# A change to a kernel

A Trainium2 kernel in raw Bass. Each change is traced through the code before it is run; then its result is given, and at the end why.

## The reference

~~~python
import numpy as np
import jax
import jax.numpy as jnp
def _softmax(x, axis=-1):
    return jax.nn.softmax(x, axis=axis)
def _gelu(x):
    return jax.nn.gelu(x, approximate=True)
def _silu(x):
    return jax.nn.silu(x)
def _sigmoid(x):
    return jax.nn.sigmoid(x)
def _layernorm(x, axis=-1, eps=1e-05):
    m = jnp.mean(x, axis=axis, keepdims=True)
    v = jnp.var(x, axis=axis, keepdims=True)
    return (x - m) / jnp.sqrt(v + eps)
def _scatter_add(tgt, idx, src, axis=0):
    return tgt.at[idx].add(src)
def _segment_sum(src, seg, n):
    return jax.ops.segment_sum(src, seg, n)
kernel_name = 'mk_adj_preln_d1_adj_r2_d2340b'
def setup_inputs(seed: int=0):
    np.random.seed(seed)
    _w = jnp.asarray
    def _rec_inputs():
        import jax
        import jax.numpy as jnp
        _gk = jax.random.key(seed)
        x = -0.0005207 + 1.001 * jax.random.normal(jax.random.fold_in(_gk, 1), (8192, 128), jnp.float32)
        _a = jax.random.bernoulli(jax.random.fold_in(_gk, 2), 0.000244141, (8192, 8192))
        _a = jnp.logical_or(_a, jnp.swapaxes(_a, -1, -2))
        _a = jnp.logical_or(_a, jnp.eye(8192, dtype=bool))
        _af = _a.astype(jnp.float32)
        _af = _af * jax.random.uniform(jax.random.fold_in(_gk, 3), (8192, 8192), jnp.float32, 0.05, 1)
        adj = _af
        return (x, adj)
    x, adj = _rec_inputs()
    def _L0_gnn_setup():
        import jax, jax.numpy as jnp
        import numpy as np
        N = 4096
        D_IN = 128
        D_OUT = 128
        key = jax.random.key(seed)
        k1, k2, k3 = jax.random.split(key, 3)
        x = jax.random.normal(k1, (N, D_IN), dtype=jnp.float32)
        adj = jax.random.uniform(k2, (N, N), dtype=jnp.float32)
        W = jax.random.normal(k3, (D_OUT, D_IN), dtype=jnp.float32) * (1.0 / np.sqrt(D_IN))
        return {'x': x, 'adj': adj, 'W': W}
    _L0_gnn_all = _L0_gnn_setup()
    _L0_gnn_in = {k: v for k, v in _L0_gnn_all.items() if k in ('W',)}
    del _L0_gnn_all
    return {'x': x, 'adj': adj, 'L0_gnn_W': _L0_gnn_in['W']}
def reference(x, adj, L0_gnn_W):
    import jax
    import jax.numpy as jnp
    def _L0_gnn_ref(x, adj, W):
        import jax, jax.numpy as jnp
        import numpy as np
        N = 4096
        D_IN = 128
        D_OUT = 128
        A_hat = adj + jnp.eye(adj.shape[0], dtype=adj.dtype)
        d_inv_sqrt = jnp.sum(A_hat, axis=1) ** (-0.5)
        A_norm = d_inv_sqrt[:, None] * A_hat * d_inv_sqrt[None, :]
        support = x @ W.T
        out = A_norm @ support
        return jax.nn.relu(out)
    h = jnp.maximum(_layernorm(x, axis=-1), 0.0)
    x = x + _L0_gnn_ref(h, adj, L0_gnn_W)
    return x
_drawn_inputs = setup_inputs
def setup_inputs(seed=0):
    import zlib
    import numpy as np
    out = dict(_drawn_inputs(seed))
    spreads = {}
    factors = {}
    for name, (base, spread) in spreads.items():
        noise = np.random.default_rng([zlib.crc32(name.encode()), seed]).standard_normal(out[name].shape)
        drawn = base * np.exp(spread * noise) if base else spread * noise
        out[name] = jnp.asarray(drawn.astype(out[name].dtype))
    for name, factor in factors.items():
        out[name] = (out[name] * factor).astype(out[name].dtype)
    return out
~~~

## The kernel

This version passes the check below. Lines that stand in the diff are not repeated here, as marked.

~~~python
import concourse.bass as bass
from concourse import mybir
from contextlib import ExitStack
F32 = mybir.dt.float32
F32R = mybir.dt.float32r
ALU = mybir.AluOpType
ACT = mybir.ActivationFunctionType
AX = mybir.AxisListType
def gnn_kernel(nc: bass.Bass, x: bass.AP, adj: bass.AP, w: bass.AP, out: bass.AP):
    P = 128
    N, D = x.shape
    B = 4
    Q = P // B
    G = 512
    NB = N // G
    NT = N // P
    R = G // P
    C = G // Q
    CELL = N // B // NB
    BAND = 2
    MOST = 4
    SLOTS = 2
    TURNS = 2
    BANKS = 5
    DVE_C = 5
    FIRST = 4
    JUNKS = 4
    XC = 4
    TX = NT // XC
# ... lines 30 to 38 stand in the diff
        return [(first + n * i // k, n * (i + 1) // k - n * i // k) for i in range(k)] if n > 0 else []
    landing = []
    far, left, again = {}, {}, {}
# ... lines 42 to 48 stand in the diff
        left[u] = []
        for v, n in split(0, u):
            left[u].append(len(landing))
            landing.append(("left", u, v, n, 0))
    for u in range(NB):
        again[u] = []
# ... lines 55 to 61 stand in the diff
    def column(s):
        column_at[s] = len(order)
        for i in range(max(0, s - BAND), s + 1):
            order.append((i, s, None))
    for s in range(NB):
        stripe_at[s] = len(order)
        own = [(s, v, m) for m in left[s] for v in range(landing[m][2], landing[m][2] + landing[m][3])]
        before = 0 if NB - 1 - s - BAND > 4 else min(FIRST, max(0, s - 1))
        order += own[:before]
        if s > 0:
            column(s - 1)
        order += own[before:]
    stripe_at[NB] = len(order)
    rest = [(u, v, m) for u in range(NB) for m in again[u] for v in range(landing[m][2], landing[m][2] + landing[m][3])]
    order += rest[:FIRST]
    column(NB - 1)
    order += rest[FIRST:]
    place = {(u, v): n for n, (u, v, m) in enumerate(order)}
    FAR_ROWS = NB - 1 - BAND
    def group(u, v):
        return u if v <= u + BAND else NB + u
    first_of, last_of = {}, {}
    for n, (u, v, m) in enumerate(order):
# ... lines 85 to 90 stand in the diff
    def combined_at(n):
        return last_final(n) + 5
    ctx = ExitStack()
    with ctx:
        def sb(name, shape, dt=F32):
            return ctx.enter_context(nc.sbuf_tensor(name, shape, dt))
        def pb(name, shape):
            return ctx.enter_context(nc.psum_tensor(name, shape, F32))
# ... lines 99 to 105 stand in the diff
        support = sb("support", [P, NT, D])
        acc = sb("acc", [D, FAR_ROWS, G])
        slot = [sb(f"slot{i}", [P, MOST * C * CELL]) for i in range(SLOTS)]
        near = [sb(f"near{i}", [P, C, 2 * CELL]) for i in range(2)]
        third = [sb(f"third{i}", [P, C, CELL]) for i in range(3)]
        adjT = [sb(f"adjT{i}", [P, R, G]) for i in range(TURNS)]
        junk = [sb(f"junk{i}", [P, G], mybir.dt.bfloat16) for i in range(JUNKS)]
# ... lines 113 to 119 stand in the diff
        stats = sb("stats", [P, NT, 6])
        mean = sb("mean", [P, NT])
        gap = sb("gap", [P, NT])
        var = sb("var", [P, NT])
        rstd = sb("rstd", [P, NT])
        shift = sb("shift", [P, NT])
        h = [acc[:, i, :].rearrange("p (r d) -> p r d", d=D) for i in range(2)]
        hT = [acc[:, 2 + i, :] for i in range(2)]
        last_a = near[0][:].rearrange("p c j -> p (c j)")
        fin = [last_a[:, i * G:(i + 1) * G] for i in range(2)]
        y = [last_a[:, (2 + i) * G:(3 + i) * G].rearrange("p (r d) -> p r d", d=D) for i in range(2)]
        xin = [last_a[:, (4 + i) * G:(5 + i) * G].rearrange("p (r d) -> p r d", d=D) for i in range(2)]
# ... lines 132 to 140 stand in the diff
        ld_third = [sem(f"ld_third{i}") for i in range(3)]
        stats_chain, stats_ok, var_ok, rstd_ok = sem("stats_chain"), sem("stats_ok"), sem("var_ok"), sem("rstd_ok")
# ... lines 143 to 148 stand in the diff
        t_done, used, kept_acc = sem("t_done"), sem("used"), sem("kept_acc")
        fin_ok, back_done, y_sum, y_ok, o_ok = sem("fin_ok"), sem("back_done"), sem("y_sum"), sem("y_ok"), sem("o_ok")
        ld_xin = [sem(f"ld_xin{i}") for i in range(2)]
        st_out = [sem(f"st_out{i}") for i in range(2)]
        block = ctx.enter_context(nc.Block())
        def piece(m):
# ... lines 155 to 162 stand in the diff
            return third[u % 3][:]
        def kept_cells(u):
            return min(BAND + 1, NB - u)
        def load_cells(queue, quarters, m):
            kind, u, v, n, _ = landing[m]
            for b in quarters:
# ... lines 169 to 179 stand in the diff
                if kind == "again":
                    queue.wait_ge(t_done, place[u, v + n - 1] + 1)
                else:
                    queue.wait_ge(act_freed, by_act[m - SLOTS])
                if kind == "left":
                    queue.wait_ge(dve_freed, by_dve[m - SLOTS])
            if landing[m][0] == "far":
                load_far(queue, quarters, m)
            else:
                load_cells(queue, quarters, m)
        def load_kept(queue, quarters, u):
            n = min(2, NB - u)
            if u >= 2:
                queue.wait_ge(t_done, place[u - 2, u - 1] + 1)
            for b in quarters:
                queue.dma_start(near[u % 2][b * Q:(b + 1) * Q, :, :n * CELL],
                                adj_v[u, b, :, :, u * CELL:(u + n) * CELL]).then_inc(ld_near[u % 2], 16)
            if u + BAND < NB:
                if u >= 3:
                    queue.wait_ge(t_done, place[u - 3, u - 1] + 1)
                for b in quarters:
                    queue.dma_start(third[u % 3][b * Q:(b + 1) * Q, :, :],
                                    adj_v[u, b, :, :, (u + 2) * CELL:(u + 3) * CELL]).then_inc(ld_third[u % 3], 16)
        last_piece = {(far[u] + left[u])[-1]: u for u in range(NB)}
        @block.sync
        def _(sp):
            def load_xin(n):
# ... lines 207 to 218 stand in the diff
            sp.dma_start(w_sb[:], w).then_inc(ld_w, 16)
# ... lines 220 to 226 stand in the diff
                    load_kept(sp, (0, 1), last_piece[m])
            stored = 0
            for u in range(FAR_ROWS):
                for m in again[u]:
                    load_piece(sp, (0, 1), m)
                if u == 0:
                    sp.wait_ge(t_done, column_at[NB - 1] + BAND + 1)
                    load_xin(0)
                    load_xin(1)
                elif u >= 2:
                    done = NB - FAR_ROWS + u - 1
                    while stored < done:
                        store(stored)
                        stored += 1
            while stored < NB:
                store(stored)
                stored += 1
            for c in range(2):
                sp.wait_ge(st_out[c], 16 * B * NB // 2)
# ... lines 246 to 268 stand in the diff
                nc.gpsimd.tensor_tensor(rstd[:, ts], var[:, ts], power[:], ALU.pow).then_inc(rstd_ok, 1)
                pool.wait_ge(rstd_ok, q + 1)
                nc.gpsimd.tensor_tensor(shift[:, ts], mean[:, ts], rstd[:, ts], ALU.mult).then_inc(stats_ok, 1)
            for u in range(NB):
                pool.wait_ge(total_ok, u + 1)
                nc.gpsimd.tensor_tensor(dinv[:, u * R:(u + 1) * R], total[:], power[:, :R], ALU.pow).then_inc(root_ok, 1)
            for n in range(NB):
                pool.wait_ge(ld_xin[n % 2], 16 * B * (n // 2 + 1))
                if n >= 2:
                    pool.wait_ge(st_out[n % 2], 16 * B * (n // 2))
                pool.wait_ge(y_ok, n + 1)
# ... lines 280 to 286 stand in the diff
                pe.wait_ge(h_ok, R * (b + 1))
                for r in range(R):
                    ins = nc.tensor.transpose(hT_bank[b % 2][:, r * P:(r + 1) * P], h[b % 2][:, r, :], ident[:])
                ins.then_inc(hT_ps, 1)
            def h_product(b):
                pe.wait_ge(hT_ok, b + 1)
                if b >= 2:
                    pe.wait_ge(sup_ok, b - 1)
                for r in range(R):
                    ins = nc.tensor.matmul(sup_bank[b % 2][:, r * D:(r + 1) * D], hT[b % 2][:, r * P:(r + 1) * P], wT[:],
                                           start=True, stop=True)
                ins.then_inc(sup_ps, 1)
            pe.wait_ge(wT_ok, 1)
            h_transpose(0)
            for b in range(NB):
                if b + 1 < NB:
# ... lines 303 to 316 stand in the diff
                g = group(u, v)
                pe.wait_ge(t_done, n + 1)
                pe.wait_ge(s_ready, v + 1)
                if n == first_of[g] and g >= BANKS:
                    if g - BANKS < FAR_ROWS:
                        pe.wait_ge(kept_acc, g - BANKS + 1)
                    else:
                        pe.wait_ge(fin_ok, g - BANKS - FAR_ROWS + 1)
                for r in range(R):
                    ins = nc.tensor.matmul(bank[g % BANKS][:], support[:, v * R + r, :], adjT[n % TURNS][:, r, :],
                                           start=(n == first_of[g] and r == 0), stop=(n == last_of[g] and r == R - 1))
                ins.then_inc(used, 1)
            back = 0
            for s in range(NB + 1):
                end = stripe_at[s + 1] if s < NB else len(order)
                early = stripe_at[s] if s == 0 else min(column_at[s - 1], stripe_at[s] + 1)
                for n in range(stripe_at[s], early):
                    product(n)
                if s > 0:
                    fold_sums(s - 1)
                for n in range(early, end):
                    product(n)
                    if back < NB and n >= 4 + last_final(back):
                        rows_back(back)
                        back += 1
            while back < NB:
                rows_back(back)
                back += 1
        @block.scalar
        def _(act):
            def layernorm(b):
                act.wait_ge(stats_ok, b // (TX // R) + 1)
                if b >= 2:
                    act.wait_ge(hT_ps, b - 1)
                for r in range(R):
                    t = b * R + r
                    nc.scalar.activation(h[b % 2][:, r, :], support[:, t, :], ACT.Relu, bias=shift[:, t:t + 1],
                                         scale=rstd[:, t:t + 1]).then_inc(h_ok, 1)
            def next_piece(m):
# ... lines 356 to 367 stand in the diff
                n = cells.shape[2]
                for c in range(DVE_C, C):
                    at = before * (C - DVE_C) + c - DVE_C
                    if at >= JUNKS:
                        act.wait_ge(junk_done, at - JUNKS + 1)
                    nc.scalar.activation(junk[at % JUNKS][:, :n], cells[:, c, :], ACT.Copy,
                                         accum_out=part[u % 2][:, k, c:c + 1]).then_inc(junk_done, 1)
            def left_sums(m, k, before):
                act.wait_ge(ld_slot[m % SLOTS], landed[m])
                late_sums(piece(m), landing[m][1], k, before)
                act.wait_ge(junk_done, (before + 1) * (C - DVE_C))
                act.sem_inc(act_freed, 1)
                next_piece(m)
            def keep(u):
                act.wait_ge(used, last_of[u] + 1)
                nc.scalar.activation(acc[:, u, :], bank[u % BANKS][:], ACT.Copy).then_inc(kept_acc, 1)
            def relu(n):
                act.wait_ge(y_sum, n + 1)
                for r in range(R):
                    t = finals[n] * R + r
                    ins = nc.scalar.activation(y[n % 2][:, r, :], y[n % 2][:, r, :], ACT.Relu, scale=dinv[:, t:t + 1])
                ins.then_inc(y_ok, 1)
# ... lines 390 to 399 stand in the diff
                    act.wait_ge(total_ok, s - 1)
                if s == 0:
# ... lines 402 to 411 stand in the diff
                act.wait_ge(ld_near[s % 2], 16 * B * (s // 2 + 1))
                late_sums(near[s % 2][:, :, :min(2, NB - s) * CELL], s, len(left[s]), summed)
                summed += 1
                act.wait_ge(junk_done, summed * (C - DVE_C))
                act.sem_inc(act_sums, 1)
                if s >= BAND + 1:
                    keep(s - BAND - 1)
            rectified = 0
            for m in range(again[0][0] + SLOTS, len(landing)):
                kind, u, v, n, _ = landing[m - SLOTS]
                while rectified < NB and combined_at(rectified) < place[u, v + n - 1]:
                    relu(rectified)
                    rectified += 1
                load_piece(act, (2, 3), m)
            while rectified < NB:
                relu(rectified)
                rectified += 1
        @block.vector
        def _(dve):
            def row_statistics(q):
                dve.wait_ge(ld_x[q], 16 * B)
                for t in range(q * TX, (q + 1) * TX):
                    ins = nc.vector.bn_stats(stats[:, t, :], support[:, t, :])
                ins.then_inc(stats_chain, 1)
            def statistics(q):
                ts = slice(q * TX, (q + 1) * TX)
                done = q * CHAIN_X
                dve.wait_ge(stats_chain, done + 1)
                even, odd = stats[:, ts, 0:3], stats[:, ts, 3:6]
                nc.vector.tensor_tensor(mean[:, ts], even[:, :, 1], odd[:, :, 1], ALU.add).then_inc(stats_chain, 1)
                nc.vector.tensor_tensor(gap[:, ts], even[:, :, 1], odd[:, :, 1], ALU.subtract).then_inc(stats_chain, 1)
                nc.vector.tensor_tensor(var[:, ts], even[:, :, 2], odd[:, :, 2], ALU.add).then_inc(stats_chain, 1)
                dve.wait_ge(stats_chain, done + 3)
                nc.vector.tensor_scalar(mean[:, ts], mean[:, ts], -0.5, None, ALU.mult)
                nc.vector.scalar_tensor_tensor(out=gap[:, ts], in0=gap[:, ts], scalar=D / 4, in1=gap[:, ts],
                                               op0=ALU.mult, op1=ALU.mult).then_inc(stats_chain, 1)
                dve.wait_ge(stats_chain, done + 5)
                nc.vector.tensor_tensor(var[:, ts], var[:, ts], gap[:, ts], ALU.add).then_inc(stats_chain, 1)
                dve.wait_ge(stats_chain, done + CHAIN_X)
                nc.vector.tensor_scalar(var[:, ts], var[:, ts], 1 / D, EPS, ALU.mult, ALU.add).then_inc(var_ok, 1)
            def hT_out(b):
                dve.wait_ge(hT_ps, b + 1)
                if b >= 2:
                    dve.wait_ge(sup_ps, b - 1)
                nc.vector.tensor_copy(hT[b % 2], hT_bank[b % 2][:]).then_inc(hT_ok, 1)
            def support_out(b):
# ... lines 458 to 463 stand in the diff
                u, v, m = order[n]
                if n >= TURNS:
                    dve.wait_ge(used, n - TURNS + 1)
                if m is None:
                    cells = kept(u, v)
                else:
                    dve.wait_ge(ld_slot[m % SLOTS], landed[m])
# ... lines 471 to 477 stand in the diff
            def kept_sums(u):
                n = min(2, NB - u)
                dve.wait_ge(ld_near[u % 2], 16 * B * (u // 2 + 1))
                ins = early_sums(near[u % 2][:, :, :n * CELL], u, len(left[u]), DVE_C)
                if u + BAND < NB:
                    dve.wait_ge(ld_third[u % 3], 16 * B * (u // 3 + 1))
                    ins = early_sums(third[u % 3], u, len(left[u]) + 1, C)
                ins.then_inc(dve_sums, 1)
            def fold_parts(u):
                count = len(left[u]) + (2 if u + BAND < NB else 1)
# ... lines 488 to 501 stand in the diff
                    t = u * R + r
                    ins = nc.vector.tensor_scalar(support[:, t, :], support[:, t, :], dinv[:, t:t + 1], None, ALU.mult)
                ins.then_inc(s_ready, 1)
            def finish(n):
                u = finals[n]
                if n == 0:
                    dve.wait_ge(t_done, column_at[NB - 1] + BAND + 1)
                if n >= 2:
                    dve.wait_ge(back_done, n - 1)
                if n < NB - FAR_ROWS:
                    dve.wait_ge(used, last_of[u] + 1)
                    nc.vector.tensor_copy(fin[n % 2], bank[u % BANKS][:]).then_inc(fin_ok, 1)
                else:
                    dve.wait_ge(used, last_of[NB + u] + 1)
                    dve.wait_ge(kept_acc, u + 1)
                    nc.vector.tensor_tensor(fin[n % 2], bank[(NB + u) % BANKS][:], acc[:, u, :],
                                            ALU.add).then_inc(fin_ok, 1)
            def combine(n):
                u = finals[n]
                dve.wait_ge(back_done, n + 1)
                if n >= 2:
                    dve.wait_ge(o_ok, n - 1)
                nc.vector.tensor_tensor(y[n % 2], pre[n % 2][:].rearrange("p (r d) -> p r d", d=D),
                                        support[:, u * R:(u + 1) * R, :], ALU.add).then_inc(y_sum, 1)
            dve.wait_ge(wT_ps, 1)
            nc.vector.tensor_copy(wT[:], pre[0][:, :D]).then_inc(wT_ok, 1)
            for q in range(XC):
                row_statistics(q)
                statistics(q)
            for b in range(NB):
                hT_out(b)
# ... lines 533 to 539 stand in the diff
                lead = 0 if s == 0 else column_at[s - 1] - stripe_at[s]
                steps = [min(1, lead), min(2, lead), min(4, lead)]
                for n in range(stripe_at[s], end + 1):
                    at = n - stripe_at[s]
                    if s > 0:
                        if at == steps[0]:
                            fold_parts(s - 1)
                        if at == steps[1]:
                            totals(s - 1)
                        if at == steps[2]:
                            scale_support(s - 1)
                    if n < end:
                        transposes(n)
                    if s == NB and n < end:
                        if combined < finished and n >= combined_at(combined):
                            combine(combined)
                            combined += 1
                        if finished < NB and n >= 2 + last_final(finished):
                            finish(finished)
                            finished += 1
                if s < NB:
                    kept_sums(s)
            while combined < NB:
                if finished < NB:
                    finish(finished)
                    finished += 1
                combine(combined)
                combined += 1
_INS = ['x', 'adj', 'L0_gnn_W']
_OUTS = [((8192, 128), 'float32')]
def kernel(**inputs):
    import numpy as _np
    import concourse.bacc as _bacc
    from concourse import mybir as _mybir
    from concourse.bass_utils import run_bass_kernel_spmd as _run
    nc = _bacc.Bacc("TRN2", target_bir_lowering=False, num_devices=1)
    arrays, args = {}, []
    for name in _INS:
        a = _np.ascontiguousarray(inputs[name])
        arrays[f"in_{name}_dram"] = a
        args.append(nc.dram_tensor(f"in_{name}_dram", a.shape, _mybir.dt.from_np(a.dtype), kind="ExternalInput").ap())
    for i, (shape, dtype) in enumerate(_OUTS):
        dt = _mybir.dt.from_np(_np.dtype(dtype))
        args.append(nc.dram_tensor(f"out_{i}_dram", shape, dt, kind="ExternalOutput").ap())
    gnn_kernel(nc, *args)
    r = _run(nc, [arrays], core_ids=[0])
    got = tuple(r.results[0][f"out_{i}_dram"] for i in range(len(_OUTS)))
    return got[0]
~~~

## The check

Each version is built for the chip and then run in the instruction-level simulator with its race detector on. The run must end, and the outputs must be finite and agree with the reference within bounds. A version can fail by a data race, a semaphore race, a deadlock, NaN or inf, wrong values, a read of memory that it has not written, or a refusal by the build. The simulator fills memory that was never written with NaN and refuses most reads of bytes that still belong to an earlier tile. The race detector takes semaphore waits and drains, with what follows from them, as order. Queue order serves between TensorE's matmuls and transposes, except in the row-tile case below; on another engine it does not order a compute instruction's write after an earlier compute instruction's read, whatever the distance. It also counts as data races, when nothing orders them, two engines on one PSUM bank and 32-partition quadrant, reads included; two matmuls from different row tiles of one tiling mode into one bank and quadrant; and two Pool instructions in which different Q7 cores both read or both write the same 16 partitions, the cores being counted from each operand's start partition. A wait on an engine's compute instruction covers its earlier compute instructions. Most reads of SBUF or PSUM bytes last written under another tensor's name are refused, padding included.

## Change 1, to the kernel above

~~~diff
--- before.py
+++ after.py
@@ -30,9 +30,13 @@
     EPS = 1e-5
     CHAIN_X = 6
     adj_v = adj.rearrange("(bb u r) (b j) -> u b r bb j", bb=B, u=NB, b=B)
-    adj_far = adj.rearrange("(bb u r) (b j) -> u bb r b j", bb=B, u=NB, b=B)
-    x_v = x.rearrange("(b u r t) f -> b r u (t f)", b=B, u=NB, r=Q)
-    out_v = out.rearrange("(b u r t) f -> b u r (t f)", b=B, u=NB, r=Q)
+    adj_far = adj.rearrange("(bb u r) (b j) -> u r bb b j", bb=B, u=NB, b=B)
+    x_v = x.rearrange("(b t r) f -> b r t f", b=B, t=NT, r=Q)
+    out_v = out.rearrange("(b t r) f -> b r t f", b=B, t=NT, r=Q)
+    def split(first, end):
+        n = end - first
+        k = -(-n // MOST)
+        return [(first + n * i // k, n * (i + 1) // k - n * i // k) for i in range(k)] if n > 0 else []
     def split(first, end):
         n = end - first
         k = -(-n // MOST)
@@ -42,7 +46,7 @@
     for u in range(NB):
         cells = NB - 1 - u - BAND
         far[u] = []
-        per = 0 if cells <= 0 else min(B, MOST * C // (R * cells))
+        per = 0 if cells <= 0 else min(B, MOST * C // (B * cells))
         for b0 in range(0, B if per else 0, per or 1):
             far[u].append(len(landing))
             landing.append(("far", u, b0, min(per, B - b0), cells))
@@ -55,7 +59,9 @@
         for v, n in split(u + BAND + 1, NB):
             again[u].append(len(landing))
             landing.append(("again", u, v, n, 0))
-    landed = [16 * B * (m // SLOTS + 1) for m in range(len(landing))]
+    def transfers(m):
+        return 2 * landing[m][3] if landing[m][0] == "far" else B
+    landed = [16 * sum(transfers(k) for k in range(m % SLOTS, m + 1, SLOTS)) for m in range(len(landing))]
     by_act = [sum(landing[k][0] != "again" for k in range(m + 1)) for m in range(len(landing))]
     by_dve = [sum(landing[k][0] == "left" for k in range(m + 1)) for m in range(len(landing))]
     order, began, column_at, stripe_at = [], {}, {}, {}
@@ -85,6 +91,8 @@
         g = group(u, v)
         first_of.setdefault(g, n)
         last_of[g] = n
+    folded_by = [sum(2 if far[k] else 1 for k in range(u + 1)) for u in range(NB)]
+    masked_by = [sum(2 if far[k] or k == FAR_ROWS else 1 for k in range(u + 1)) for u in range(NB)]
     finals = [u for u in range(FAR_ROWS, NB)] + list(range(FAR_ROWS))
     def last_final(n):
         return last_of[finals[n] if n < NB - FAR_ROWS else NB + finals[n]]
@@ -99,7 +107,12 @@
         def sem(name):
             return ctx.enter_context(nc.semaphore(name))
         ident = sb("ident", [P, P])
-        fold = sb("fold", [P, P])
+        fold = sb("fold", [P, B, Q])
+        spread = sb("spread", [P, B, Q // R, R])
+        ones_at = sb("ones_at", [P, P])
+        few = sb("few", [P, Q])
+        block_of = sb("block_of", [P, R])
+        far_of = sb("far_of", [P, R])
         own_mask = sb("own_mask", [P, R, B])
         w_sb = sb("w_sb", [D, D])
         wT = sb("wT", [D, D])
@@ -113,7 +126,11 @@
         PIECES = max(len(left[u]) for u in range(NB)) + 2
         part = [sb(f"part{i}", [P, PIECES, C]) for i in range(2)]
         folded = sb("folded", [P, C])
-        parts_of = [sb(f"parts_of{i}", [P, R, 2 * B + 1]) for i in range(2)]
+        own_quarter = sb("own_quarter", [P, B])
+        far_sum = [sb(f"far_sum{i}", [P, B]) for i in range(2)]
+        by_block = sb("by_block", [P, R, C])
+        far_by_block = sb("far_by_block", [P, R, B])
+        sums_of = sb("sums_of", [P, R, C + B + 1])
         total = sb("total", [P, R])
         power = sb("power", [P, TX])
         dinv = sb("dinv", [P, NT])
@@ -132,9 +149,9 @@
         o = [last_a[:, (6 + i) * G:(7 + i) * G].rearrange("p (r d) -> p r d", d=D) for i in range(2)]
         bank = [pb(f"bank{i}", [P, G]) for i in range(BANKS)]
         pre = [pb(f"pre{i}", [P, G]) for i in range(2)]
-        sums_bank = pb("sums_bank", [P, C])
+        sums_bank = pb("sums_bank", [P, R * (C + B)])
         hT_bank, sup_bank = (bank[0], bank[1]), (bank[2], bank[3])
-        ld_w, ident_ok, wT_ps, wT_ok = sem("ld_w"), sem("ident_ok"), sem("wT_ps"), sem("wT_ok")
+        ld_w, ident_ok, few_ok, masks_ok, wT_ps, wT_ok = sem("ld_w"), sem("ident_ok"), sem("few_ok"), sem("masks_ok"), sem("wT_ps"), sem("wT_ok")
         ld_x = [sem(f"ld_x{i}") for i in range(XC)]
         ld_slot = [sem(f"ld_slot{i}") for i in range(SLOTS)]
         ld_near = [sem(f"ld_near{i}") for i in range(2)]
@@ -143,6 +160,7 @@
         h_ok, hT_ps, hT_ok, sup_ps, sup_ok = sem("h_ok"), sem("hT_ps"), sem("hT_ok"), sem("sup_ps"), sem("sup_ok")
         act_freed, dve_freed = sem("act_freed"), sem("dve_freed")
         act_sums, dve_sums, junk_done = sem("act_sums"), sem("dve_sums"), sem("junk_done")
+        added_ok, few_copied = sem("added_ok"), sem("few_copied")
         folded_ok, sums_ps, masked_ok, total_ok, root_ok = (
             sem("folded_ok"), sem("sums_ps"), sem("masked_ok"), sem("total_ok"), sem("root_ok"))
         s_ready = sem("s_ready")
@@ -155,8 +173,8 @@
             n = landing[m][3]
             return slot[m % SLOTS][:, :C * n * CELL].rearrange("p (c j) -> p c j", c=C)
         def far_block(m):
-            kind, u, b0, n, cells = landing[m]
-            return slot[m % SLOTS][:, :R * n * cells * CELL].rearrange("p (c k) -> p c k", c=R)
+            kind, u, bb, n, cells = landing[m]
+            return slot[m % SLOTS][:, :n * B * cells * CELL].rearrange("p (a k) -> p a k", a=n)
         def kept(u, v):
             if v <= u + 1:
                 return near[u % 2][:, :, (v - u) * CELL:(v - u + 1) * CELL]
@@ -169,11 +187,12 @@
                 queue.dma_start(piece(m)[b * Q:(b + 1) * Q, :, :],
                                 adj_v[u, b, :, :, v * CELL:(v + n) * CELL]).then_inc(ld_slot[m % SLOTS], 16)
         def load_far(queue, quarters, m):
-            kind, u, b0, n, cells = landing[m]
-            to = far_block(m).rearrange("p c (b j) -> p (c b) j", b=n)
-            for bb in quarters:
-                queue.dma_start(to[bb * Q:(bb + 1) * Q, :, :],
-                                adj_far[u, bb, :, b0:b0 + n, (NB - cells) * CELL:]).then_inc(ld_slot[m % SLOTS], 16)
+            kind, u, bb, n, cells = landing[m]
+            to = far_block(m).rearrange("p a (b j) -> p a b j", b=B)
+            b0 = quarters[0]
+            for a in range(n):
+                queue.dma_start(to[:, a, b0:b0 + 2, :],
+                                adj_far[u, :, bb + a, b0:b0 + 2, (NB - cells) * CELL:]).then_inc(ld_slot[m % SLOTS], 16)
         def load_piece(queue, quarters, m):
             if m >= SLOTS:
                 kind, u, v, n, _ = landing[m - SLOTS]
@@ -207,12 +226,12 @@
                 u = finals[n]
                 for b in range(B):
                     sp.dma_start(xin[n % 2][b * Q:(b + 1) * Q, :, :],
-                                 x_v[b, :, u, :]).then_inc(ld_xin[n % 2], 16)
+                                 x_v[b, :, u * R:(u + 1) * R, :]).then_inc(ld_xin[n % 2], 16)
             def store(n):
                 u = finals[n]
                 sp.wait_ge(o_ok, n + 1)
                 for b in range(B):
-                    sp.dma_start(out_v[b, u, :, :],
+                    sp.dma_start(out_v[b, :, u * R:(u + 1) * R, :],
                                  o[n % 2][b * Q:(b + 1) * Q, :, :]).then_inc(st_out[n % 2], 16)
                 if n + 2 < NB:
                     load_xin(n + 2)
@@ -220,7 +239,7 @@
             for q in range(XC):
                 for b in (0, 1):
                     sp.dma_start(support[b * Q:(b + 1) * Q, q * TX:(q + 1) * TX, :],
-                                 x_v[b, :, q * TX // R:(q + 1) * TX // R, :]).then_inc(ld_x[q], 16)
+                                 x_v[b, :, q * TX:(q + 1) * TX, :]).then_inc(ld_x[q], 16)
             for m in range(again[0][0]):
                 load_piece(sp, (0, 1), m)
                 if m in last_piece:
@@ -246,23 +265,26 @@
         @block.gpsimd
         def _(pool):
             nc.gpsimd.memset(ident[:], 0.0).then_inc(ident_ok, 1)
-            nc.gpsimd.memset(fold[:], 0.0).then_inc(ident_ok, 1)
-            nc.gpsimd.memset(own_mask[:], 0.0).then_inc(ident_ok, 1)
-            pool.wait_ge(ident_ok, 3)
+            nc.gpsimd.memset(power[:], -0.5).then_inc(ident_ok, 1)
+            nc.gpsimd.memset(far_of[:], 0.0).then_inc(ident_ok, 1)
+            nc.gpsimd.memset(sums_of[:], 1.0).then_inc(ident_ok, 1)
+            pool.wait_ge(ident_ok, 4)
             nc.gpsimd.affine_select(out=ident[:], in_=ident[:], compare_op=ALU.not_equal, fill=1.0, base=0,
                                     pattern=[[-1, P]], channel_multiplier=1).then_inc(ident_ok, 1)
-            for k in range(-(B - 1), B):
-                pool.wait_ge(ident_ok, 4 + k + B - 1)
-                nc.gpsimd.affine_select(out=fold[:], in_=fold[:], compare_op=ALU.not_equal, fill=1.0, base=k * Q,
-                                        pattern=[[-1, P]], channel_multiplier=1).then_inc(ident_ok, 1)
             for b in range(B):
-                pool.wait_ge(ident_ok, 11 + b)
-                nc.gpsimd.memset(own_mask[b * Q:(b + 1) * Q, :, b:b + 1], 1.0).then_inc(ident_ok, 1)
-            pool.wait_ge(ident_ok, 15)
-            for i in range(2):
-                nc.gpsimd.memset(parts_of[i][:], 1.0).then_inc(ident_ok, 1)
-            nc.gpsimd.memset(power[:], -0.5).then_inc(ident_ok, 1)
-            pool.wait_ge(ident_ok, 18)
+                nc.gpsimd.memset(far_of[b * Q:(b + 1) * Q, b:b + 1], 1.0).then_inc(ident_ok, 1)
+            def ones_where(pattern, k):
+                if k:
+                    pool.wait_ge(masks_ok, k)
+                nc.gpsimd.memset(ones_at[:], 0.0).then_inc(few_ok, 1)
+                pool.wait_ge(few_ok, 2 * k + 1)
+                nc.gpsimd.affine_select(out=ones_at[:], in_=ones_at[:], compare_op=ALU.not_equal, fill=1.0, base=0,
+                                        pattern=pattern, channel_multiplier=1).then_inc(few_ok, 1)
+            ones_where([[-1, Q], [-Q, B]], 0)
+            ones_where([[-1, Q // R], [-Q // R, C]], 1)
+            ones_where([[-Q // R, R], [-Q, B], [-1, Q // R]], 2)
+            ones_where([[-1, R], [-Q, B], [-R, Q // R]], 3)
+            pool.wait_ge(ident_ok, 9)
             for q in range(XC):
                 pool.wait_ge(var_ok, q + 1)
                 ts = slice(q * TX, (q + 1) * TX)
@@ -280,7 +302,7 @@
                 nc.gpsimd.tensor_tensor(o[n % 2], y[n % 2], xin[n % 2], ALU.add).then_inc(o_ok, 1)
         @block.tensor
         def _(pe):
-            pe.wait_ge(ident_ok, 18)
+            pe.wait_ge(ident_ok, 9)
             pe.wait_ge(ld_w, 16)
             nc.tensor.transpose(pre[0][:, :D], w_sb[:], ident[:]).then_inc(wT_ps, 1)
             def h_transpose(b):
@@ -303,14 +325,20 @@
                     h_transpose(b + 1)
                 h_product(b)
             def fold_sums(u):
-                pe.wait_ge(folded_ok, u + 1)
-                nc.tensor.matmul(sums_bank[:], fold[:], folded[:], start=True, stop=True).then_inc(sums_ps, 1)
+                pe.wait_ge(folded_ok, folded_by[u])
+                ins = nc.tensor.matmul(sums_bank[:, :R * C], spread[:].rearrange("p b g c -> p (b g c)"),
+                                       by_block[:].rearrange("p t c -> p (t c)"), start=True, stop=True)
+                if far[u]:
+                    ins = nc.tensor.matmul(sums_bank[:, R * C:], fold[:].rearrange("p b r -> p (b r)"),
+                                           far_by_block[:].rearrange("p t b -> p (t b)"), start=True, stop=True)
+                ins.then_inc(sums_ps, 1)
             def rows_back(n):
                 pe.wait_ge(fin_ok, n + 1)
                 if n >= 2:
                     pe.wait_ge(y_sum, n - 1)
-                for r in range(R):
-                    ins = nc.tensor.transpose(pre[n % 2][:, r * P:(r + 1) * P], fin[n % 2][:, r * P:(r + 1) * P], ident[:])
+                by_rows = fin[n % 2].rearrange("p (c b t g) -> p t b g c", c=R, b=B, t=R)
+                for t in range(R):
+                    ins = nc.tensor.transpose(pre[n % 2][:, t * P:(t + 1) * P], by_rows[:, t, :, :, :], ident[:])
                 ins.then_inc(back_done, 1)
             def product(n):
                 u, v, m = order[n]
@@ -356,12 +384,13 @@
                 load_piece(act, (2, 3), m + SLOTS)
                 if m + SLOTS in last_piece:
                     load_kept(act, (2, 3), last_piece[m + SLOTS])
-            def far_sums(m, k):
+            def far_sums(m):
                 u = landing[m][1]
                 act.wait_ge(ld_slot[m % SLOTS], landed[m])
-                for c in range(R):
-                    ins = nc.scalar.activation(far_block(m)[:, c, :], far_block(m)[:, c, :], ACT.Copy,
-                                               accum_out=parts_of[u % 2][:, c, B + 1 + k:B + 2 + k])
+                for a in range(landing[m][3]):
+                    bb = landing[m][2] + a
+                    ins = nc.scalar.activation(far_block(m)[:, a, :], far_block(m)[:, a, :], ACT.Copy,
+                                               accum_out=far_sum[u % 2][:, bb:bb + 1])
                 ins.then_inc(act_freed, 1)
                 next_piece(m)
             def late_sums(cells, u, k, before):
@@ -390,10 +419,10 @@
             for q in range(XC):
                 for b in (2, 3):
                     act.dma_start(support[b * Q:(b + 1) * Q, q * TX:(q + 1) * TX, :],
-                                  x_v[b, :, q * TX // R:(q + 1) * TX // R, :]).then_inc(ld_x[q], 16)
+                                  x_v[b, :, q * TX:(q + 1) * TX, :]).then_inc(ld_x[q], 16)
             for m in range(SLOTS):
                 load_piece(act, (2, 3), m)
-            act.wait_ge(ident_ok, 18)
+            act.wait_ge(ident_ok, 9)
             summed = 0
             for s in range(NB):
                 if s >= 2:
@@ -402,10 +431,10 @@
                     for b in range(NB):
                         layernorm(b)
                         if b % 4 == 3:
-                            far_sums(far[0][b // 4], b // 4)
+                            far_sums(far[0][b // 4])
                 else:
-                    for k, m in enumerate(far[s]):
-                        far_sums(m, k)
+                    for m in far[s]:
+                        far_sums(m)
                 for k, m in enumerate(left[s]):
                     left_sums(m, k, summed)
                     summed += 1
@@ -458,6 +487,29 @@
                 dve.wait_ge(sup_ps, b + 1)
                 nc.vector.tensor_copy(support[:, b * R:(b + 1) * R, :].rearrange("p a f -> p (a f)"),
                                       sup_bank[b % 2][:]).then_inc(sup_ok, 1)
+            def masks():
+                dve.wait_ge(few_ok, 2)
+                nc.vector.tensor_reduce(few[:], ones_at[:].rearrange("p (r b) -> p r b", b=B), AX.X, ALU.add).then_inc(masks_ok, 1)
+                dve.wait_ge(masks_ok, 1)
+                nc.vector.tensor_copy(fold[:], few[:].unsqueeze(1).to_broadcast([P, B, Q])).then_inc(few_copied, 1)
+                dve.wait_ge(few_ok, 4)
+                dve.wait_ge(few_copied, 1)
+                nc.vector.tensor_reduce(few[:, :Q // R], ones_at[:].rearrange("p (g k) -> p g k", k=C), AX.X,
+                                        ALU.add).then_inc(masks_ok, 1)
+                dve.wait_ge(masks_ok, 2)
+                for b in range(B):
+                    ins = nc.vector.tensor_copy(spread[:, b, :, :], few[:, :Q // R].unsqueeze(2).to_broadcast([P, Q // R, R]))
+                ins.then_inc(few_copied, 1)
+                dve.wait_ge(few_ok, 6)
+                nc.vector.tensor_reduce(block_of[:], ones_at[:].rearrange("p (t k) -> p t k", t=R), AX.X, ALU.add).then_inc(masks_ok, 1)
+                dve.wait_ge(few_ok, 8)
+                nc.vector.tensor_reduce(own_mask[:].rearrange("p c b -> p (c b)"),
+                                        ones_at[:].rearrange("p (c g) -> p c g", g=Q // R), AX.X, ALU.add).then_inc(masks_ok, 1)
+                dve.wait_ge(masks_ok, 4)
+                nc.vector.tensor_reduce(own_quarter[:], own_mask[:].rearrange("p c b -> p b c"), AX.X,
+                                        ALU.add).then_inc(masks_ok, 1)
+                dve.wait_ge(masks_ok, 5)
+                dve.wait_ge(few_copied, 2)
             def early_sums(cells, u, k, most):
                 return nc.vector.tensor_reduce(part[u % 2][:, k, :most], cells[:, :most, :], AX.X, ALU.add)
             def transposes(n):
@@ -471,7 +523,7 @@
                     off = (v - landing[m][2]) * CELL
                     cells = piece(m)[:, :, off:off + CELL]
                 nc.vector.transpose(adjT[n % TURNS][:].rearrange("p t (c i) -> p t c i", i=Q),
-                                    cells.rearrange("p c (r t) -> p t c r", t=R)).then_inc(t_done, 1)
+                                    cells.rearrange("p c (t r) -> p t c r", r=Q)).then_inc(t_done, 1)
                 if m is not None and v == landing[m][2] + landing[m][3] - 1:
                     if landing[m][0] == "left":
                         early_sums(piece(m), u, left[u].index(m), DVE_C).then_inc(dve_freed, 1)
@@ -488,14 +540,29 @@
                 dve.wait_ge(act_sums, u + 1)
                 dve.wait_ge(dve_sums, u + 1)
                 nc.vector.tensor_reduce(folded[:], part[u % 2][:, :count, :].rearrange("p k c -> p c k"),
-                                        AX.X, ALU.add).then_inc(folded_ok, 1)
+                                        AX.X, ALU.add).then_inc(added_ok, 1)
+                if far[u]:
+                    nc.vector.tensor_tensor(far_by_block[:], far_sum[u % 2][:].unsqueeze(1).to_broadcast([P, R, B]),
+                                            far_of[:].unsqueeze(2).to_broadcast([P, R, B]), ALU.mult).then_inc(folded_ok, 1)
+                dve.wait_ge(added_ok, u + 1)
+                nc.vector.tensor_tensor(by_block[:], folded[:].unsqueeze(1).to_broadcast([P, R, C]),
+                                        block_of[:].unsqueeze(2).to_broadcast([P, R, C]), ALU.mult).then_inc(folded_ok, 1)
             def totals(u):
                 dve.wait_ge(sums_ps, u + 1)
-                nc.vector.tensor_tensor(parts_of[u % 2][:, :, :B], sums_bank[:].rearrange("p (c b) -> p c b", b=B),
-                                        own_mask[:], ALU.mult).then_inc(masked_ok, 1)
-                dve.wait_ge(masked_ok, u + 1)
-                nc.vector.tensor_reduce(total[:], parts_of[u % 2][:, :, :B + 1 + len(far[u])],
-                                        AX.X, ALU.add).then_inc(total_ok, 1)
+                own = own_mask[:].rearrange("p c b -> p (c b)").unsqueeze(1).to_broadcast([P, R, C])
+                ins = nc.vector.tensor_tensor(sums_of[:, :, :C], sums_bank[:, :R * C].rearrange("p (t c) -> p t c", t=R), own,
+                                              ALU.mult)
+                if far[u]:
+                    ins.then_inc(masked_ok, 1)
+                    quarter = own_quarter[:].unsqueeze(1).to_broadcast([P, R, B])
+                    ins = nc.vector.tensor_tensor(sums_of[:, :, C:C + B], sums_bank[:, R * C:].rearrange("p (t b) -> p t b", t=R),
+                                                  quarter, ALU.mult)
+                elif u == FAR_ROWS:
+                    ins.then_inc(masked_ok, 1)
+                    ins = nc.vector.memset(sums_of[:, :, C:C + B], 0.0)
+                ins.then_inc(masked_ok, 1)
+                dve.wait_ge(masked_ok, masked_by[u])
+                nc.vector.tensor_reduce(total[:], sums_of[:], AX.X, ALU.add).then_inc(total_ok, 1)
             def scale_support(u):
                 dve.wait_ge(root_ok, u + 1)
                 for r in range(R):
@@ -533,7 +600,8 @@
                 if b > 0:
                     support_out(b - 1)
             support_out(NB - 1)
-            dve.wait_ge(ident_ok, 18)
+            masks()
+            dve.wait_ge(ident_ok, 9)
             finished = combined = 0
             for s in range(NB + 1):
                 end = stripe_at[s + 1] if s < NB else len(order)
~~~

### Trace

1. The diff in order. The layout of rows changes: `x_v`, `out_v` are re-split, `adj_far` changes only the order of its output, and `split` appears twice. `per` divides by B instead of R. `landed` sums `transfers`. `folded_by` and `masked_by` are new. The masks `fold`, `spread`, `ones_at`, `few`, `block_of`, `far_of`, `own_quarter` are new. `far_sum`, `by_block`, `far_by_block`, `sums_of` replace `parts_of`. `sums_bank` grows to [P, 48]. The semaphores `few_ok`, `masks_ok`, `added_ok`, `few_copied` are new. `load_far`, the x loads and stores, the Pool preamble, `fold_sums`, `rows_back`, `far_sums`, `masks`, the transpose pattern, `fold_parts` and `totals` are rewritten.

2. Constants: N=8192, P=128, B=4, Q=32, G=512, NB=16, NT=64, R=4, C=16, CELL=128, FAR_ROWS=13. `x_v` uses "(b t r)" with t=64, r=32, so row = b*2048 + t*32 + r. `support[b*32+r, t]` therefore holds node b*2048+t*32+r. Block v covers t=4v..4v+3, which is nodes b*2048+v*128+(t*32+r), matching column cell v of each quarter, j = t*32+r.

3. `adj_v` is "(bb u r) (b j) -> u b r bb j" with bb=4, u=16, b=4, and r is inferred as 128. `piece(m)[b*Q:(b+1)*Q, :, :]` is [32, 16, n*128]. The source at [u, b] is [128, 4, j]; 128*4 = 512 = 32*16 elements in order. If the destination is p-major, row r and bb would map to p = r//4, c = (r%4)*4+bb. A copy with equal element order is how the unchanged load works. So partition b*32+g, chunk c = t'*4+bb, holds row bb*2048+u*128+g*4+t', columns of quarter b.

4. DVE transpose: `cells` [P, 16, 128] viewed "p c (t r) -> p t c r", r=32; the output is `adjT` "p t (c i)". Each 32x32 block transposes partition g within quarter b with r. So adjT[b*32+r, t, c*32+g] = adj[row(g,c), b*2048+v*128+t*32+r]. That matches `support[:, v*R+t]` by step 2. The product bank[d, c*32+g] has c = t'*4+bb, and its row is bb*2048+u*128+g*4+t'.

5. `rows_back`: output transpose t must put node (b, t*32+r) on partition b*32+r. In-block index g*4+t' = t*32+r gives g = t*8+r//4, t' = r%4. Bank column = (t'*4+b)*32+t*8+r//4. `fin` is viewed "(c b t g)" with c=4 (t'), b=4, t=4, g=8: column = c*128+b*32+t*8+g. It is permuted to "p t b g c", so partition = b*32+g*4+c = b*32+r. This matches. The stationary or moving AP has b step 32, g step 1, c step 128 plus the partition: four dims [P,4,8,4], and the output is 128 wide in `pre`, a 512-column bank. Does a transpose accept a 4-D input? The Trainium skill's SBUF page speaks of the ISA's 4-D tensor layout, so partition plus three free dims fits. FP32 input and output agree.

6. `by_block` and `far` masks. Row sums per partition: `folded[b*32+g, c]` is the quarter-b sum of the row (g, c). The target is total[bb*32+r, t] = sum over b of folded[b*32+t*8+r//4, (r%4)*4+bb]. `block_of[p, t]` = 1 if (p%32)//8 == t. `by_block[p,t,c]` = folded*block_of. `spread[p, (b g c)]`: must be 1 when p%8 == g, g = r//4 in 0..7, with c and b free. Output partition b*32+g*4+c. The result at (m, t, c) = sum over quarters of folded[.., c] for g=m's g. `own_mask[p, c(R), b(B)]` must be 1 where c = p%4 and b = p//32, flattened c*4+b. This matches.

7. Each `ones_at` pattern. First, [[-1,Q],[-Q,B]]: ones at p = r+32b, index r*4+b; reducing over b gives few[p, r] = (p%32==r). `fold` broadcasts over B: fold[p, b, r]. Second, [[-1,8],[-8,16]]: g+8k, reduced over k with k=C=16, gives p%8==g. Third, [[-8,4],[-32,4],[-1,8]]: p=8t+32b+g, reduced over 32, gives `block_of`. Fourth, [[-1,4],[-32,4],[-4,8]]: p=c+32b+4g; reduced over g gives own_mask[p,c,b]. `own_quarter[p,b]` sums over c and is 1 for b=p//32. All these are right.

8. Far sums. `adj_far` is "(bb u r) (b j) -> u r bb b j", r=128. `to[:, a, b0:b0+2, :]` gets adj_far[u, :, bb+a, b0:b0+2, tail], shape [128, 2, cells*128]. Partition p holds row bb*2048+u*128+p. `far_sum[p, bb]` sums it; `far_by_block[p,t,b]` = far_sum[p,b]*far_of[p,t], where far_of is 1 at t = p//32. `fold` maps p%32==r to every quarter. The output at (m, t, b) = far_sum[t*32+r, b], and `own_quarter` selects b=m//32. This matches.

9. Landing sizes. u=0: cells=13, per = min(4, 64//52=1) = 1, so there are four pieces, and `far[0][b // 4]` for b=3,7,11,15 takes indices 0..3. Slot use is 4*13*128 = 6656 of 8192. u=5: cells=8, per=2, 8192 elements. u=9: cells=4, per=4. u=10: cells 3, 64//12=5, min 4. Issue counts: sync and scalar each issue n transfers, giving 2n*16; `transfers` says 2*n. `landed[m]` sums same-slot pieces. For left and again pieces the count is B=4, two per queue. These agree.

10. Is one ld_slot wait open to mixed increments? A slot's reload on each queue waits for `act_freed` or `t_done` of the former piece, whose consumer waited on the full landed count. So increments of successive pieces are not in flight together.

11. `act_freed`: the last activation of a far piece increments it once. Far activations write the block in place and `far_sum`. For piece n=4 the earlier activations lack increments, but a wait covers earlier ones.

12. `far_sum[u % 2]` reuse: ACT at stripe s rewrites what DVE read in fold_parts(s-2). ACT waits `total_ok >= s-1`, and `totals(s-2)` follows it on DVE. The guard closes it. DVE's read of far_sum: it waits `act_sums >= u+1`. `act.sem_inc(act_sums, 1)` follows `junk_done` waits. In stripe s, the far activations precede `late_sums`, whose increments come later in ACT order and are awaited by summed*(C-DVE_C). That covers them.

13. Pool preamble: `ident_ok` has 4 memsets, affine_select gives 5, four far_of memsets give 9. far_of[b*32.., b:b+1] starts at 0/32/64/96. `ones_where(k)`: k=1 waits masks_ok 1, memset few_ok 3, wait 3, select 4. k=3 waits masks_ok 3, memset 7, select 8. DVE waits 2, 4, 6, 8. `masks_ok` reaches 3 after the block_of reduce, freeing ones_at. For k=0 the wait is few_ok 1. Fine.

14. `masks` on DVE: `few` rewrite waits few_copied 1. The spread copies wait masks_ok 2; four copies, the last increments to 2. `own_quarter` waits masks_ok 4. The PE's read of fold and spread in `fold_sums(0)` follows `folded_ok`, issued after DVE waited few_copied 2. Pool deadlock: Pool is in `ones_where` before its q loop over `var_ok`. k=1 waits for masks_ok 1, produced by `masks()`. But `masks()` stands after `support_out(NB - 1)` on the DVE queue.

15. Does DVE reach `masks()` without Pool? `hT_out(0)` waits `hT_ps >= 1`; PE's `h_transpose(0)` waits `h_ok >= 4`; ACT's `layernorm(0)` waits `stats_ok >= 1`; `stats_ok` comes only from Pool's q loop, which stands after the four `ones_where` calls and `pool.wait_ge(ident_ok, 9)`. Pool's second call executes `pool.wait_ge(masks_ok, 1)` first. Is any other `masks_ok` increment printed? All are inside `masks()`, and its sole printed call is after `support_out(NB - 1)`. The cycle: Pool waits masks_ok, DVE waits hT_ps, PE waits h_ok, ACT waits stats_ok, Pool.

16. Could the diff's order mislead? The hunk shows `masks()` directly after `support_out(NB - 1)`, replacing nothing earlier, while `ones_where([[-1, Q // R], [-Q // R, C]], 1)` precedes `for q in range(XC)`. Both positions are printed, and engine queues run in order. The cycle has no timing dependence.

17. Remaining: `sums_of` is set to 1.0, so column 20 supplies the identity's one; from u=13 columns 16..19 are zeroed by DVE. masked_by counts 2 for u<13 and u=13, 1 after. The operands of `totals` read one PSUM tensor. These places raise nothing earlier than step 15.

18. The arithmetic of the new layout holds, but the wait cycle of step 15 is certain on every schedule and stands near the start, before any output. The forecast is that the run stops with Pool, DVE, PE and ACT waiting on each other.

Verdict before the run: it deadlocks (chance of passing: 3 in 100).

### Result

The version was refused by the build.

~~~text
AssertionError: matmul: the stationary operand (lhsT) lowers to [[4096, 128], [32, 4], [1, 8], [128, 4]], which must be a [K, M] pattern with exactly one free dimension (got 4 dims including the partition dim); slice or rearrange lhsT so its free dims merge (the compiler back end: "RHS AP can only have one free dimension")
  line 652, in kernel: gnn_kernel(nc, *args)
  line 303, in gnn_kernel: @block.tensor
  line 368, in _: rows_back(back)
  line 341, in rows_back: ins = nc.tensor.transpose(pre[n % 2][:, t * P:(t + 1) * P], by_rows[:, t, :, :, :], ident[:])
~~~

## Trying a fix

The message says that the stationary operand of a transpose may have one free dimension only. In `rows_back`, `by_rows[:, t, :, :, :]` lowers to steps and counts [32, 4], [1, 8], [128, 4]: b, g and c of the column c*128 + b*32 + t*8 + g. No two neighbours merge. The line `by_rows = ...` set it off; step 5 let it pass. A repair has to keep the row order and give each transpose 128 evenly stepped columns. `finish`, which writes `fin` anyway, can permute there, one t per instruction, with three free dimensions. The other printed transposes and matmuls slice or merge evenly. Behind the refusal stands the cycle of steps 14 and 15: Pool waits for `masks_ok` before its statistics, on which DVE depends before `masks()`. `masks()` has to come before `hT_out(0)`.

~~~diff
--- before.py
+++ after.py
@@ -337,7 +337,6 @@
                 if n >= 2:
                     pe.wait_ge(y_sum, n - 1)
-                by_rows = fin[n % 2].rearrange("p (c b t g) -> p t b g c", c=R, b=B, t=R)
                 for t in range(R):
-                    ins = nc.tensor.transpose(pre[n % 2][:, t * P:(t + 1) * P], by_rows[:, t, :, :, :], ident[:])
+                    ins = nc.tensor.transpose(pre[n % 2][:, t * P:(t + 1) * P], fin[n % 2][:, t * P:(t + 1) * P], ident[:])
                 ins.then_inc(back_done, 1)
             def product(n):
@@ -576,12 +575,19 @@
                 if n >= 2:
                     dve.wait_ge(back_done, n - 1)
+                to = fin[n % 2].rearrange("p (t b g c) -> p t c b g", t=R, b=B, c=R)
                 if n < NB - FAR_ROWS:
                     dve.wait_ge(used, last_of[u] + 1)
-                    nc.vector.tensor_copy(fin[n % 2], bank[u % BANKS][:]).then_inc(fin_ok, 1)
+                    sums = bank[u % BANKS][:].rearrange("p (c b t g) -> p t c b g", c=R, b=B, t=R)
+                    for t in range(R):
+                        ins = nc.vector.tensor_copy(to[:, t, :, :, :], sums[:, t, :, :, :])
                 else:
                     dve.wait_ge(used, last_of[NB + u] + 1)
                     dve.wait_ge(kept_acc, u + 1)
-                    nc.vector.tensor_tensor(fin[n % 2], bank[(NB + u) % BANKS][:], acc[:, u, :],
-                                            ALU.add).then_inc(fin_ok, 1)
+                    sums = bank[(NB + u) % BANKS][:].rearrange("p (c b t g) -> p t c b g", c=R, b=B, t=R)
+                    kept_part = acc[:, u, :].rearrange("p (c b t g) -> p t c b g", c=R, b=B, t=R)
+                    for t in range(R):
+                        ins = nc.vector.tensor_tensor(to[:, t, :, :, :], sums[:, t, :, :, :], kept_part[:, t, :, :, :],
+                                                      ALU.add)
+                ins.then_inc(fin_ok, 1)
             def combine(n):
                 u = finals[n]
@@ -593,4 +599,5 @@
             dve.wait_ge(wT_ps, 1)
             nc.vector.tensor_copy(wT[:], pre[0][:, :D]).then_inc(wT_ok, 1)
+            masks()
             for q in range(XC):
                 row_statistics(q)
@@ -601,5 +608,4 @@
                     support_out(b - 1)
             support_out(NB - 1)
-            masks()
             dve.wait_ge(ident_ok, 9)
             finished = combined = 0
~~~

Each transpose now reads 128 adjacent columns, in the order b*32 + g*4 + c that the rows need. `fin_ok` still rises once per block, on the last of four writes, so its counts hold. With `masks()` first, DVE and Pool finish the masks before the statistics and the cycle is gone. The risk is in the vector block, which the refused build had not reached: its broadcasts, and the new operands with three free dimensions. The counts and buffer reuse recount cleanly. Chance of passing: 79 in 100.

The patched version failed with a data race.

~~~text
RaceCondition: Serialization hazard (Pool instruction with Q7 core 2 writing SBUF partitions 32-47 then Pool instruction with Q7 core 0 writing SBUF partitions 32-47): the earlier instruction is Pool instruction #10 and engine Pool is only synchronized with Pool instructions through #8 when the current instruction issues; two Q7 cores both reading, or both writing, the same 16 SBUF partitions at the same time can corrupt data and hang the Pool engine (seen on trn2 hardware). Make the Pool engine wait for the earlier instruction's completion before it issues the current one.
Earlier instruction:
I-610 :  PL TensorScalarAffineSelect out=[dt.float32@ident_set:[[128, 128], [1, 128]]] in=[R[Pool_val_1065353216_611], dt.float32@ident_set:[[128, 128], [1, 128]]] base=0 pattern=[[-1, 128]] channel_multiplier=1 compare_op=AluOpType.not_equal fill_value=nan  update:S[ident_ok]++1
Current instruction:
[cut]
~~~

### A second try, on top of the first

The run shows the first fault gone: the build accepts the transposes. A fault that it hid now shows; the message is cut at the current instruction. The earlier one is the `affine_select` on `ident`, whose core 2 writes partitions 32-47 and which raises `ident_ok` to 5. Pool has waited for 4 only. The `far_of` memset for b = 1 starts at partition 32, so its core 0 writes partitions 32-47, likely the cut instruction. The change set this off by dropping the waits that stood round the memsets of quarters. The same slip follows: the first `ones_at` memset starts at partition 0 without waiting for the quarters, though its core 2 writes 32-47. Pool must wait for 5 before the quarters and 9 after them; among themselves the quarters are disjoint.

~~~diff
--- before.py
+++ after.py
@@ -272,6 +272,8 @@
             nc.gpsimd.affine_select(out=ident[:], in_=ident[:], compare_op=ALU.not_equal, fill=1.0, base=0,
                                     pattern=[[-1, P]], channel_multiplier=1).then_inc(ident_ok, 1)
+            pool.wait_ge(ident_ok, 5)
             for b in range(B):
                 nc.gpsimd.memset(far_of[b * Q:(b + 1) * Q, b:b + 1], 1.0).then_inc(ident_ok, 1)
+            pool.wait_ge(ident_ok, 9)
             def ones_where(pattern, k):
                 if k:
@@ -285,5 +287,4 @@
             ones_where([[-Q // R, R], [-Q, B], [-1, Q // R]], 2)
             ones_where([[-1, R], [-Q, B], [-R, Q // R]], 3)
-            pool.wait_ge(ident_ok, 9)
             for q in range(XC):
                 pool.wait_ge(var_ok, q + 1)
~~~

The quarters now start after the select has ended, and the masks after all four quarters. Every later Pool instruction starts at partition 0 and so maps cores to partitions alike. `ident_ok` still ends at 9 and both waits name counts that Pool reaches alone, so no cycle arises. The whole kernel was built, but the run stopped early: races or wrong values in the new folding, totals and permuted writes could still show, though their waits recount cleanly. Chance of passing: 82 in 100.

The patched version passed the check.

The run confirms that the refusal and the race are gone and the outputs agree; the patched version was not run on a chip. The patch cures the faults and keeps the new layout. It gives up overlap: DVE builds the masks before its statistics, and the `far_of` memset for b = 0 waits too, though it maps cores as the select does. "`masks()` has to come before `hT_out(0)`" is false: `ones_where` could instead follow Pool's statistics loop. No run tested that move alone. The first try placed the risk in the vector block and held that the counts and buffer reuse recount cleanly. The race it then met was in the Pool preamble, where two waits were missing. The current instruction of that race is cut from the message, so that it is the `far_of` memset for b = 1 is inferred. No run tested either Pool wait alone.

## Why change 1 failed

The rule that decides the refusal is the message's own: a stationary operand has exactly one free dimension, and the data operand of a transpose is the stationary one. Before the change, `rows_back` sliced `fin` contiguously, and that protected it.

The second fault has another rule. The GPSIMD page of the Trainium skill says that consecutive Pool instructions are no barrier between Q7 cores, and the check counts the cores from each operand's start partition. Two Pool instructions therefore need a wait between them where different cores both read or both write the same 16 partitions, even in different tensors. A memset that starts at partition 32, 64 or 96 meets this with one that starts at partition 0 and covers all 128 partitions. Before the change, `pool.wait_ge(ident_ok, 11 + b)` ahead of each quarter and `pool.wait_ge(ident_ok, 15)` after them protected the memsets of `own_mask`.

On a chip. The build refuses this version, so no program exists and nothing reaches a chip.

The trace in hindsight. Step 5 went wrong. It asked "Does a transpose accept a 4-D input?" and closed with "partition plus three free dims fits". The 4-D layout is the general operand encoding; it does not give the limit of a stationary operand, and the step left "stationary or moving" undecided.

Step 13 counted `ident_ok` and noted that `far_of` starts at 0/32/64/96, but did not ask which Q7 cores write there. It ended with "Fine", and the second fault passed.

Step 1 gives `sums_bank` as [P, 48], but R·(C+B) = 4·20 = 80 columns. It also calls `fold` new, though the kernel had it as [P, P] and the change gives it another shape.

The wait cycle of steps 14 to 16 stands in the printed code. No run shows it, because the build refused first and the first try already moved `masks()`. The patched version cannot have it, since its run ended. Step 18 ranked it first although a build refusal precedes any run.

To carry over. When a change feeds a rearranged view to a TensorE transpose or as a matmul's stationary operand, write out its steps and counts and check that the free dims merge into one. Do this before tracing semaphores, because the build judges it first. Then, for Pool instructions, adjacent or not, count the Q7 cores from each operand's start partition and look for a wait wherever different cores both read or both write the same 16 partitions. Different starts alone do not call for one: the four quarters are disjoint and need none among themselves.
